# A change to a kernel

A Trainium2 kernel in raw Bass. Each change is traced through the code before it is run; then its result is given, and at the end why.

## The inputs

From the reference program:

~~~python
kernel_name = 'mk_macaron_d1_jaxref_r8_3c3bdf'
~~~

The reference program's inputs, by name, type and shape:

~~~text
L0_attn_x: float32 [1, 1024, 256]
L0_attn_Wq: float32 [256, 256]
L0_attn_bq: float32 [256]
L0_attn_Wk: float32 [256, 64]
L0_attn_bk: float32 [64]
L0_attn_Wv: float32 [256, 64]
L0_attn_bv: float32 [64]
L0_attn_Wo: float32 [256, 256]
L0_attn_bo: float32 [256]
L0_ffn_gate_w: float32 [16, 256]
L0_ffn_sgate_w: float32 [1, 256]
L0_ffn_w13: float32 [16, 352, 256]
L0_ffn_w2: float32 [16, 256, 176]
L0_ffn_shared_gate_up_w: float32 [1408, 256]
L0_ffn_shared_down_w: float32 [256, 704]
~~~

## The kernel

This version passes the check below. Parts that the changes do not touch are left out, as marked.

~~~python
import concourse.bass as bass
from concourse import mybir
from contextlib import ExitStack
F32, F16, BF16, I32 = mybir.dt.float32, mybir.dt.float16, mybir.dt.bfloat16, mybir.dt.int32
ALU, ACT, AX = mybir.AluOpType, mybir.ActivationFunctionType, mybir.AxisListType
P = 128
T, D = 1024, 256
TT = T // P
KC = D // P
NE, FE, FS = 16, 176, 704
TOPK = 4
FEXP = NE * FE
MX = FEXP // P
MT = -(-(FEXP + FS) // P)
FR = FEXP + FS - (MT - 1) * P
assert 2 * FR == P
NS = MT - MX
NX = T * 4 // P + NE - 1
FB = FE - P
WGU = 2 * KC * FE
WE_N = 2 * WGU + 4 * D
OFF_A, OFF_B = 2 * WGU, 2 * WGU + 2 * D
NST = 4
CAP = T + P
XR = D + NE + 16
PACK = 6
NG_E = 4
WC = 3 * D
NG = NE + 1
NC = 2
CH = T // NC
TPC = TT // NC
NP = TT // 2
NH, NKV, HD = 32, 8, 8
GQ = NH // NKV
QW, KW = NH * HD, NKV * HD
QKV = QW + 2 * KW
ROW = 32
GLO = P // ROW
GHI = NKV // GLO
EPS = 1e-5
WS = 64.0
NEG = -1.0e30
SCALE = HD ** -0.5
RING = 3
NA = 3
ORDER = (0, 1, 3, 4, 7, 6, 5, 2)
LEAN = {("m", 1): 0.25, ("st", 2): -0.5, ("f2b", 0): 0.25, ("q1", 2): -0.5, ("q1", 0): 1.0, ("f2b", 2): -0.5,
# ... lines 49 to 51 left out
UH = NH // GHI
AHEAD = 1
NROT = 4
LN_TILES = (TPC, 2)
LOW_POOL = (0, 1, 2, 3, 4, 5)
OUT_DVE = (3, 6)
LN_BASE = (0, 2, 6)
RINGED = ("pj", "kx", "q1", "m", "q2", "f1", "f2b", "f3")
def max_pieces(t):
    first, rest, out = min(t + 1, 4), max(t - 3, 0), []
    for h in range(0, NH, 4):
        out += [(i, 4 // first, 0, first) for i in range(h, h + 4, 4 // first)]
        if rest:
            out += [(i, 4 // rest, 4, rest) for i in range(h, h + 4, 4 // rest)]
    return out
def attention_schedule():
    PE, DVE, ACTE, POOL = range(4)
# ... lines 69 to 72 left out
    for i, t in enumerate(ORDER):
        streams[0].append(("q1", i))
        pieces = max_pieces(t)
        for n, piece in enumerate(pieces):
# ... lines 77 to 80 left out
            if (n + 1) % (len(pieces) // GHI) == 0:
# ... lines 82 to 85 left out
                else:
                    late.append(u)
    n, last = 0, None
    for i, t in enumerate(ORDER):
        for g in range(GHI):
# ... lines 91 to 158 left out
    def start(i, engine):
        e, j, cost, after, _ = queue[i][engine][at[i][engine]]
        begin = free[engine]
        if j:
            if (e, j - 1) not in ended:
                return None
            begin = max(begin, ended[e, j - 1] + 0.15)
        after = [a for a in after if a[1] >= 0]
        if j == 0 and e[0] in RINGED and len(ring) >= RING:
            after.append(ring[len(ring) - RING])
        for a in after:
            if a not in done:
                return None
            begin = max(begin, done[a])
        return begin
    while any(at[i][n] < len(queue[i][n]) for i in range(len(streams)) for n in range(4)):
        ready = []
        for i in range(len(streams)):
            for engine in range(4):
                if at[i][engine] < len(queue[i][engine]):
                    begin = start(i, engine)
                    if begin is not None:
                        lean = LEAN.get((queue[i][engine][at[i][engine]][0][0], engine), 0)
                        ready.append((begin - lean, i, engine, begin))
        _, i, engine, begin = min(ready)
        e, j, cost, _, final = queue[i][engine][at[i][engine]]
# ... lines 185 to 198 left out
def staging_jobs():
    jobs = [("S", s) for s in range(NS)]
    for g, pairs in enumerate(((0, 2, 4), (6, 8, 10), (12, 14, 16), (18, 20))):
        jobs += [("P", m) for m in pairs] + [("A", g), ("B", g)]
    return jobs + [("Q", k) for k in range(KC)] + [("V", 0)]
def expert_spans(m):
    f, out = m * P, []
    while f < (m + 1) * P:
        e, i = divmod(f, FE)
        n = min(FE - i, (m + 1) * P - f)
        out.append((e, i, f - m * P, n))
        f += n
    return out
def build(nc, x_in, w_in, gate_in, qkvo_in, bias_in, rope_in, ident_in, mask_in, out):
    ctx = ExitStack()
    with ctx:
        def sb(name, shape, dt):
            return ctx.enter_context(nc.sbuf_tensor(name, shape, dt))
        def sem(name):
            return ctx.enter_context(nc.semaphore(name))
        psum = ctx.enter_context(nc.psum_tensor("psum", [P, 8 * 512], F32))
        bank = [psum[:, 512 * i:512 * (i + 1)] for i in range(8)]
        xg_dram = nc.dram_tensor("xg_dram", (NE * CAP + P, XR), F32).ap()
        acc_dram = [[nc.dram_tensor(f"acc_dram{f}{a}", (T + P, D), F32).ap() for a in range(NA)] for f in range(2)]
# ... lines 223 to 237 left out
        xn = R1[:, 0:2048].rearrange("p (t d) -> p t d", t=TT)
        row_f = R1[:, 2048:2048 + TT * XR].rearrange("p (t n) -> p t n", t=TT)
        row_i = R1[:, 2048:2048 + TT * XR].bitcast(I32).rearrange("p (t n) -> p t n", t=TT)
        row_h = R1[:, 2048:2048 + TT * XR].bitcast(F16).rearrange("p (t n) -> p t n", t=TT)
        x_hl = row_h[:, :, 0:2 * D].rearrange("p t (a d) -> p t a d", a=2)
        cf = row_f[:, :, D:D + NE]
        token = row_i[:, :, D + NE:XR]
        v = R1[:, 0:2048].rearrange("p (s c n) -> p s c n", s=2, c=NC)
# ... lines 246 to 269 left out
        vals = sb("vals", [P, TT, NKV, 32], F32)
        early = vals[:, :, :, :].rearrange("p t g n -> p (t g n)")[:, 0:(TOPK - 1) * XR]
        early_f = early.rearrange("p (i n) -> p i n", n=XR)
        early_i = early.bitcast(I32).rearrange("p (i n) -> p i n", n=XR)
# ... lines 274 to 295 left out
        tab_p = o_tok[0:1, 128:144].bitcast(I32)
        o_hl = sb("o_hl", [P, 2, D], F16)
        oTT = sb("oTT", [P, 2, KC, P], F16)
        st = sb("st", [P, TT, 6], F32)
        mv = sb("mv", [P, TT, 2], F32)
        sd = sb("sd", [P, TT], F32)
        rs = sb("rs", [P, TT], F32)
        lg = sb("lg", [P, TT, NG], F32)
        mx = sb("mx", [P, TT], F32)
        ex = sb("ex", [P, TT, NG], F32)
        zeros2 = ex[:, :, :].rearrange("p t n -> p (t n)")[:, 0:P]
        den = sb("den", [P, TT, 2], F32)
        rden = sb("rden", [P, TT, 2], F32)
        pr = sb("pr", [P, TT, NE + TOPK], F32)
        top = sb("top", [P, TT, 8], F32)
        rest = sb("rest", [P, TT, NE + TOPK], F32)
        coef = sb("coef", [P, 4], F32)
        add_to = sb("add_to", [P, 8], I32)
        coef_of = sb("coef_of", [P, NE], F32)
        ones = sb("ones", [P, P], F16)
        below = sb("below", [P, P], F16)
        e_row = sb("e_row", [P, NE], F32)
        step128 = sb("step128", [P, TT], F32)
        index = sb("index", [P, NX + 1], F32)
        place = sb("place", [P, PACK], F32)
        s_x = [sem(f"s_x{t}") for t in range(TT)]
        s_const = sem("s_const")
        s_late = sem("s_late")
        s_w = [sem(f"s_w{i}") for i in range(NST)]
        s_dve = sem("s_dve")
        s_pool = sem("s_pool")
        s_iota = sem("s_iota")
        s_whi = sem("s_whi")
        s_wlo = sem("s_wlo")
        s_ghi = sem("s_ghi")
        s_glo = sem("s_glo")
        s_var = sem("s_var")
        s_sd = sem("s_sd")
        s_xn = sem("s_xn")
        s_xh = sem("s_xh")
        s_xl = [sem(f"s_xl{h}") for h in range(2)]
        s_xps = sem("s_xps")
        s_xT = sem("s_xT")
        s_xTd = sem("s_xTd")
        s_lg = sem("s_lg")
        s_d = sem("s_d")
        s_ex = sem("s_ex")
        s_sel = sem("s_sel")
        s_rank = sem("s_rank")
        s_rank_read = sem("s_rank_read")
        s_slot = sem("s_slot")
        s_tab = sem("s_tab")
        s_pad_src = sem("s_pad_src")
        s_tab_p = sem("s_tab_p")
        s_zero = [sem(f"s_zero{f}") for f in range(2)]
        s_token = sem("s_token")
        s_coef = sem("s_coef")
        s_scat = [sem(f"s_scat{i}") for i in range(TOPK)]
        s_pad = sem("s_pad")
        s_laid = sem("s_laid")
        s_gu = [sem(f"s_gu{c}") for c in range(NC)]
        s_sg = [sem(f"s_sg{c}") for c in range(NC)]
        s_v = [sem(f"s_v{c}") for c in range(NC)]
        s_hhi = [sem(f"s_hhi{c}") for c in range(NC)]
        s_hlo = [sem(f"s_hlo{c}") for c in range(NC)]
        s_y = [sem(f"s_y{c}") for c in range(NC)]
        s_shared = sem("s_shared")
        s_xg = [sem(f"s_xg{i}") for i in range(8)]
        s_xgp = sem("s_xgp")
        s_xgT = sem("s_xgT")
        s_gue = sem("s_gue")
        s_sge = sem("s_sge")
        s_he = sem("s_he")
        s_hhie = sem("s_hhie")
        s_hloe = sem("s_hloe")
        s_hp = sem("s_hp")
        s_hTe = sem("s_hTe")
        s_ye = sem("s_ye")
        s_ysb = sem("s_ysb")
        s_add = [sem(f"s_add{i}") for i in range(NA)]
        s_acc_first = [sem(f"s_acc_first{g}") for g in range(NP)]
        s_acc_next = [sem(f"s_acc_next{g}") for g in range(NP)]
        s_acc = [sem(f"s_acc{g}") for g in range(NP)]
        s_zero_src = sem("s_zero_src")
        s_w_zero = sem("s_w_zero")
        s_hagain = sem("s_hagain")
        s_comb = sem("s_comb")
        s_ident = sem("s_ident")
        s_out = sem("s_out")
        s_ready = sem("s_ready")
        s_swap = sem("s_swap")
        s_rot = sem("s_rot")
        s_qkhi = sem("s_qkhi")
        s_qklo = sem("s_qklo")
        s_fill = [sem(f"s_fill{i}") for i in range(RING)]
        s_free = [sem(f"s_free{i}") for i in range(RING)]
        s_m = sem("s_m")
        s_st = sem("s_st")
        s_exp = sem("s_exp")
        s_pv = sem("s_pv")
        s_oT = sem("s_oT")
        s_ohi = sem("s_ohi")
        s_olo = sem("s_olo")
        N_CONST, N_LATE = 2 * 16, 2 * 16
        jobs = staging_jobs()
        events, dve_events, act_events, pool_events = attention_schedule()
        values_done = sum(e[0] == "pv" for e in events)
        low_done = [2 * TPC + len(LOW_POOL), 2 * TPC + TT - len(LOW_POOL)]
        assert events[:2] == [("pj", 0), ("pj", 1)]
        turn = {e: n for n, e in enumerate(e for e in events if e[0] in RINGED)}
        last_m = {2 * e[2] + e[3][0] // UH: e for e in events if e[0] == "m"}
        ring_bank = [bank[4], bank[5], bank[7]]
        unit_end = {e[2]: e[1] + 1 for e in events if e[0] == "pv"}
        x_bank, gu_bank, h_bank, y_bank = bank[2:4], bank[0:2], bank[4:6], bank[6:8]
        def filled(eng, e):
            eng.wait_ge(s_fill[turn[e] % RING], turn[e] // RING + 1)
            return ring_bank[turn[e] % RING]
        def taken(eng, e):
            eng.wait_ge(s_free[turn[e] % RING], turn[e] // RING + 1)
        def lows_up_to(p):
            own = p in LOW_POOL
            return s_xl[0 if own else 1], 2 * TPC + sum((q in LOW_POOL) == own for q in range(p + 1))
        def transposed_out(eng, p):
            if p in OUT_DVE:
                eng.wait_ge(s_xTd, sum(q in OUT_DVE for q in range(p + 1)))
            else:
                eng.wait_ge(s_xT, 2 * TT + sum(q not in OUT_DVE for q in range(p + 1)))
        def free_of(e):
            return s_free[turn[e] % RING]
        def tile_rows(n, kind):
            s = n % NX
            rows, first = {F32: (row_f, early_f), F16: (row_h, early_h), I32: (row_i, early_i)}[kind]
            return first[:, s, :] if s < TOPK - 1 else rows[:, n % 8, :]
        def adds_up_to(n):
            return 16 * (n // NA + 1)
        def loads_up_to(j):
            return j // NST + 1
        def job_parts(j, part):
            kind, i = jobs[j]
            src = stage[:, j % NST, :]
            if kind == "S":
                return [(W_sh[:, part, i, :], src[:, 0:WC])]
            if kind == "Q":
                return [(qkvo_h[:, part, i, :], src[:, 0:QKV + D])]
            if kind == "V":
                return [(bias_h[0:1, part, :], src[0:1, 0:QKV + D])]
            if kind == "P":
                out = []
                for half in range(2):
                    tile = src[:, half * 2 * D:(half + 1) * 2 * D].rearrange("p (u k n) -> p k u n", u=2, k=KC)
                    for e, f, c, n in expert_spans(i + half):
                        to = W_ex[:, e, part * WGU:(part + 1) * WGU].rearrange("p (k u f) -> p k u f", k=KC, u=2)
                        out += [(to[:, k, :, f:f + n], tile[:, k, :, c:c + n]) for k in range(KC)]
                return out
            off = OFF_A if kind == "A" else OFF_B
            at = [(0, P)] if kind == "A" else [(64, FB)] if part else [(0, 64), (64, FB)]
            return [(W_ex[r:r + rows, NG_E * i:NG_E * (i + 1), off + part * D:off + (part + 1) * D],
                     src[0:rows].rearrange("p (e n) -> p e n", e=NG_E)) for r, rows in at]
        def jobs_of_position(s, c):
            counts = (1, 1, 1, 2, 2, 2, 2, 2, 2, 2, 2, 1)
            first = 1 + sum(counts[:2 * s + c])
            return range(first, first + counts[2 * s + c])
        job_of_tile = {1: 21, 3: 22, 5: 23, 7: 24, 13: 25, 15: 26, 16: 27}
        group_jobs = [max(j for j, job in enumerate(jobs) if job == ("B", g)) + 1 for g in range(NE // NG_E)]
        block = ctx.enter_context(nc.Block())
        w_rows = w_in.rearrange("m p n -> (m p) n")[:, 2 * D:3 * D]
        def load_job(eng, j):
            kind, i = jobs[j]
            to, done = stage[:, j % NST, :], s_w[j % NST]
            if kind == "S":
                eng.dma_start(to[:, 0:WC], w_in[MX + i]).then_inc(done, 16)
            elif kind == "Q":
                eng.dma_start(to[:, 0:QKV + D], qkvo_in[:, i, :]).then_inc(done, 16)
            elif kind == "V":
                eng.dma_start(to[0:1, 0:QKV + D], bias_in[0:1, :]).then_inc(done, 16)
            elif kind == "P":
                eng.dma_start(to.rearrange("p (m n) -> p m n", m=2),
                              w_in[i:i + 2, :, 0:2 * D].rearrange("m p n -> p m n")).then_inc(done, 16)
            else:
                rows = w_rows[NG_E * i * FE:NG_E * (i + 1) * FE, :].rearrange("(e f) n -> f e n", e=NG_E)
                to = to.rearrange("p (e n) -> p e n", e=NG_E)
                if kind == "A":
                    eng.dma_start(to, rows[0:P]).then_inc(done, 16)
                else:
                    eng.dma_start(to[0:FB], rows[P:FE]).then_inc(done, 16)
        @block.sync
        def _(sp):
            def load_tokens(f, s):
                n = f * NX + s
                if s == 0:
                    sp.wait_ge(s_tab, f + 1)
                    sp.wait_ge(s_pad, 16 * (NE + 1))
                if s < TOPK:
                    sp.wait_ge(s_scat[TOPK - 1 - s], 16 * TT * (f + 1))
                if n >= 8:
                    sp.wait_ge(s_xgp, n - 7)
                    sp.wait_ge(s_coef, n - 7)
                r = sp.value_load(tab_r[0:1, s:s + 1], min_val=0, max_val=NE * CAP)
                sp.dma_start(tile_rows(n, F32), xg_dram[bass.ds(r, P), :]).then_inc(s_xg[n % 8], 16)
            def fill_pads():
                sp.wait_ge(s_pad_src, 1)
                sp.dma_start(xg_dram[NE * CAP:NE * CAP + P, :], pad_f).then_inc(s_pad, 16)
                sp.wait_ge(s_tab_p, 1)
                for k in range(TOPK):
                    sp.wait_ge(s_scat[k], 16 * TT)
                for e in range(NE):
                    r = sp.value_load(tab_p[0:1, e:e + 1], min_val=0, max_val=NE * CAP - P)
                    sp.dma_start(xg_dram[bass.ds(r, P), :], pad_f).then_inc(s_pad, 16)
            def lay_pads(e):
                sp.dma_start(xg_dram[e * CAP:(e + 1) * CAP, :].rearrange("(j p) d -> p j d", p=P),
                             pad_f.unsqueeze(1).to_broadcast([P, CAP // P, XR])).then_inc(s_laid, 16)
            def clear_first(a):
                sp.dma_start(acc_dram[0][a].rearrange("(t p) d -> p t d", p=P),
                             zeros.unsqueeze(1).to_broadcast([P, TT + 1, D])).then_inc(s_zero[0], 16)
            def clear_second(i):
                a, half = i // 2, slice(i % 2 * P, (i % 2 + 1) * P)
                sp.dma_start(acc_dram[1][a][:, half].rearrange("(t p) d -> p t d", p=P),
                             zeros2.unsqueeze(1).to_broadcast([P, TT + 1, P])).then_inc(s_zero[1], 16)
            def load_sums(f):
                last = f * NX + NX - 1
                sp.wait_ge(s_ye, last + 1)
                for i, n in enumerate((last - 2, last - 1, last)):
                    sp.wait_ge(s_add[n % NA], adds_up_to(n))
                    done = (s_acc_first, s_acc_next, s_acc)[i]
                    for g in range(NP):
                        rows = acc_dram[f][n % NA][g * 2 * P:(g + 1) * 2 * P, :].rearrange("(t p) d -> p t d", p=P)
                        sp.dma_start(acc[(2, 0, 1)[i]][:, 2 * g:2 * g + 2, :], rows).then_inc(done[g], 16)
            xv = x_in.rearrange("(t p) d -> t p d", p=P)
            for t in range(TT):
                sp.dma_start(x_res[:, t, :], xv[t]).then_inc(s_x[t], 16)
                if t == TPC - 1:
                    sp.dma_start(ident[:], ident_in).then_inc(s_const, 16)
                    sp.dma_start(gate_f[:], gate_in).then_inc(s_const, 16)
                if t >= TT - 2:
                    load_job(sp, t - TT + 2)
            for j in range(2, NST):
                load_job(sp, j)
            sp.dma_start(maskf, mask_in).then_inc(s_late, 16)
            sp.dma_start(rope[:], rope_in).then_inc(s_late, 16)
            fill_pads()
            ov = out.rearrange("(t p) d -> p t d", p=P)
            for f in range(2):
                if f:
                    sp.wait_ge(s_zero_src, 1)
                    for e in range(NE):
                        sp.wait_ge(s_m, max(e, 1))
                        if e < 2 * NA:
                            clear_second(e)
                        lay_pads(e)
                for s in range(NX):
                    load_tokens(f, s)
                    if f == 0 and 3 <= s < 3 + NA:
                        clear_first(s - 3)
                load_sums(f)
            for g in range(NP):
                pair = slice(2 * g, 2 * g + 2)
                sp.wait_ge(s_comb, NP + g + 1)
                sp.dma_start(ov[:, pair, :], x_res[:, pair, :]).then_inc(s_out, 16)
            sp.wait_ge(s_out, 16 * NP)
        @block.gpsimd
        def _(pool):
            def constants():
                nc.gpsimd.iota(e_row[:], pattern=[[CAP, NE]], base=1, channel_multiplier=0,
                               allow_small_or_imprecise_dtypes=True)
                nc.gpsimd.iota(step128[:], pattern=[[P, TT]], base=0, channel_multiplier=0,
                               allow_small_or_imprecise_dtypes=True)
                nc.gpsimd.iota(index[:], pattern=[[1, NX + 1]], base=0, channel_multiplier=0,
                               allow_small_or_imprecise_dtypes=True)
                for j in range(PACK):
                    nc.gpsimd.memset(place[:, j:j + 1], float(NE ** j))
                nc.gpsimd.memset(ones[:], 1.0)
                nc.gpsimd.memset(zeros, 0.0).then_inc(s_pool, 1)
                pool.wait_ge(s_pool, 1)
                nc.gpsimd.affine_select(out=below[:], in_=ones[:], pattern=[[1, P]], compare_op=ALU.is_gt, fill=0.0,
                                        base=0, channel_multiplier=-1).then_inc(s_iota, 1)
            def attention_tiles(s):
                if s == 18:
                    pool.wait_ge(s_wlo, len(jobs))
                    nc.gpsimd.memset(kT[:, 0:NKV // 2, :].rearrange("p g n -> p (g n)").bitcast(F32), 0.0)
                elif s == 24:
                    nc.gpsimd.memset(kT[:, NKV // 2:NKV, :].rearrange("p g n -> p (g n)").bitcast(F32), 0.0)
                elif s == 28:
                    nc.gpsimd.memset(kaug[:], 0.0)
                    nc.gpsimd.memset(vals[:], 0.0).then_inc(s_pool, 1)
                elif s == 30:
                    nc.gpsimd.memset(zeros2, 0.0).then_inc(s_zero_src, 1)
                elif s == 32:
                    pool.wait_ge(s_pool, 2)
                    nc.gpsimd.memset(kaug[:, :, :, 24:26], 1.0)
                    nc.gpsimd.memset(vals[:, :, :, HD:HD + 1], 1.0).then_inc(s_ready, 1)
            def pad_rows():
                nc.gpsimd.memset(pad_f[:, 0:D + NE], 0.0)
                nc.gpsimd.iota(pad_f[:, D + NE:XR].bitcast(I32), pattern=[[0, XR - D - NE]], base=T,
                               channel_multiplier=1).then_inc(s_pad_src, 1)
            def token_numbers():
                nc.gpsimd.iota(token, pattern=[[P, TT], [0, XR - D - NE]], base=0,
                               channel_multiplier=1).then_inc(s_token, 1)
            def low_parts(r):
                for t in range(TPC):
                    if r == 1 and t == 2:
                        pool.wait_ge(s_comb, NP)
                        nc.gpsimd.memset(qaug[:, :, :, 24:32], 0.0).then_inc(s_ready, 1)
                    pool.wait_ge(s_xh, r * TT + t + 1)
                    nc.gpsimd.tensor_tensor(x_hl[:, t, 1, :], xn[:, t, :], x_hl[:, t, 0, :],
                                            ALU.subtract).then_inc(s_xl[0], 1)
            def scatter(f):
                pool.wait_ge(s_token, f + 1)
                pool.wait_ge(s_slot, f + 1)
                for h in range(2):
                    pool.wait_ge(s_xl[h], low_done[h] if f else TPC)
                if f:
                    pool.wait_ge(s_laid, 16 * NE)
                for k in reversed(range(TOPK)):
                    for t in range(TT):
                        nc.gpsimd.indirect_dma_start(
                            xg_dram, bass.IndirectOffsetOnAxis(ap=slot[:, t, k:k + 1], axis=0),
                            row_f[:, t, :], None).then_inc(s_scat[k], 16)
            def add_up(f, s):
                n = f * NX + s
                pool.wait_ge(s_ysb, n + 1)
                if s == 0:
                    pool.wait_ge(s_zero[f], 32 * NA if f else 16 * NA)
                if n >= NA:
                    pool.wait_ge(s_add[n % NA], adds_up_to(n - NA))
                nc.gpsimd.indirect_dma_start(
                    acc_dram[f][n % NA], bass.IndirectOffsetOnAxis(ap=add_to[:, n % 8:n % 8 + 1], axis=0),
                    y_sb[:, n % 4, :], None, compute_op=ALU.add).then_inc(s_add[n % NA], 16)
            constants()
            token_numbers()
            pad_rows()
            nc.gpsimd.memset(W_ex[:, :, OFF_B + D:WE_N].bitcast(F32), 0.0).then_inc(s_w_zero, 1)
            low_parts(0)
            scatter(0)
            for s in range(NX):
                add_up(0, s)
                attention_tiles(s)
            low_parts(1)
            for _, p in pool_events:
                pool.wait_ge(s_xh, 2 * TT + p + 1)
                nc.gpsimd.tensor_tensor(x_hl[:, ORDER[p], 1, :], xn[:, ORDER[p], :], x_hl[:, ORDER[p], 0, :],
                                        ALU.subtract).then_inc(s_xl[0], 1)
            token_numbers()
            scatter(1)
            for s in range(NX):
                add_up(1, s)
        @block.scalar
        def _(act):
            def weights_high(j):
                act.wait_ge(s_w[j % NST], 16 * loads_up_to(j))
                parts = job_parts(j, 0)
                for to, src in parts:
                    ins = nc.scalar.activation(to, src, ACT.Copy, scale=WS)
                ins.then_inc(s_whi, 1)
                if j >= 1 and j + NST - 1 < len(jobs):
                    act.wait_ge(s_wlo, j)
                    load_job(act, j + NST - 1)
            def layer_norm(r):
                def deviation(g):
                    act.wait_ge(s_var, LN_BASE[r] + g + 1)
                    part = slice(g * LN_TILES[r], (g + 1) * LN_TILES[r])
                    nc.scalar.activation(sd[:, part], mv[:, part, 1], ACT.Sqrt).then_inc(s_sd, 1)
                def high_part(t):
                    act.wait_ge(s_xn, r * TT + t + 1)
                    nc.scalar.activation(x_hl[:, t, 0, :], xn[:, t, :], ACT.Copy).then_inc(s_xh, 1)
                def evacuate(t):
                    act.wait_ge(s_xps, r * TT + t + 1)
                    ps = bank[t % 4][:, 0:256].bitcast(F16).rearrange("p (a k n) -> p a k n", a=2, k=KC)
                    nc.scalar.activation(xT[:, :, :, t * P:(t + 1) * P], ps, ACT.Copy).then_inc(s_xT, 1)
                deviation(0)
                for t in range(TPC):
                    high_part(t)
                    if r == 1 and t % 2:
                        deviation(t // 2 + 1)
                if r == 0:
# ... lines 670 to 680 left out
            def silu(f, s, c):
                n, rows = f * NS + s, FR if s == NS - 1 else P
                act.wait_ge(s_gu[c], n + 1)
                if n >= 1:
                    act.wait_ge(s_v[c], n)
                nc.scalar.activation(sg[0:rows, c, :], bank[c][0:rows, :], ACT.Silu,
                                     scale=1.0 / WS).then_inc(s_sg[c], 1)
            def high(f, s, c):
                n, rows = f * NS + s, FR if s == NS - 1 else P
                act.wait_ge(s_v[c], n + 1)
                if n >= 2:
                    act.wait_ge(s_y[c], n - 1)
                nc.scalar.activation(hT[0:rows, 0, s % 2, c * CH:(c + 1) * CH], v[0:rows, s % 2, c, :],
                                     ACT.Copy).then_inc(s_hhi[c], 1)
            def tokens_out(n):
                act.wait_ge(s_xgp, n + 1)
                if n >= 2:
                    act.wait_ge(s_gue, n - 1)
                nc.scalar.activation(xgT[:, n % 2, :], x_bank[n % 2][:, 0:256].bitcast(F16),
                                     ACT.Copy).then_inc(s_xgT, 1)
            def silu_expert(n):
                act.wait_ge(s_gue, n + 1)
                if n >= 2:
                    act.wait_ge(s_he, n - 1)
                nc.scalar.activation(sg_e[:, n % 2, :], gu_bank[n % 2][:, 0:FE], ACT.Silu,
                                     scale=1.0 / WS).then_inc(s_sge, 1)
            def high_expert(n):
                act.wait_ge(s_he, n + 1)
                if n >= 2:
                    act.wait_ge(s_hp, n - 1)
                nc.scalar.activation(h_hi[:, n % 2], h_e[:, n % 2, :], ACT.Copy).then_inc(s_hhie, 1)
                nc.scalar.activation(h_again[:, n % 2], h_e[:, n % 2, P:FE], ACT.Copy).then_inc(s_hagain, 1)
# ... lines 713 to 798 left out
        def _(dve):
            chain = [0]
            def link(ins):
                chain[0] += 1
                ins.then_inc(s_dve, 1)
                dve.wait_ge(s_dve, chain[0])
            def layer_norm(r):
                size = LN_TILES[r]
                def statistics(g):
# ... lines 808 to 818 left out
                    var = mv[:, g * size:(g + 1) * size, 1]
                    nc.vector.tensor_scalar(var, var, EPS, None, ALU.add).then_inc(s_var, 1)
                def normalise(t):
                    if t % size == 0:
                        g = t // size
                        dve.wait_ge(s_sd, LN_BASE[r] + g + 1)
                        part = slice(t, t + size)
                        link(nc.vector.reciprocal(rs[:, part], sd[:, part]))
                    nc.vector.tensor_scalar(xn[:, t, :], x_res[:, t, :], mv[:, t, 0:1], rs[:, t:t + 1],
                                            ALU.subtract, ALU.mult).then_inc(s_xn, 1)
                def low_part(t):
                    dve.wait_ge(s_xh, r * TT + t + 1)
                    nc.vector.tensor_tensor(x_hl[:, t, 1, :], xn[:, t, :], x_hl[:, t, 0, :],
                                            ALU.subtract).then_inc(s_xl[1], 1)
# ... lines 833 to 859 left out
            def router(f):
                dve.wait_ge(s_lg, f + 1)
                link(nc.vector.tensor_scalar(lg[:], bank[6][:, 0:TT * NG].rearrange("p (t e) -> p t e", t=TT),
                                             1.0 / WS, None, ALU.mult))
                link(nc.vector.tensor_reduce(mx[:], lg[:, :, 0:NE], axis=AX.X, op=ALU.max))
                nc.vector.tensor_tensor(lg[:, :, 0:NE], lg[:, :, 0:NE],
                                        mx[:, :].unsqueeze(2).to_broadcast([P, TT, NE]), ALU.subtract)
                nc.vector.tensor_scalar(lg[:, :, NE:NG], lg[:, :, NE:NG], -1.0, None, ALU.mult).then_inc(s_d, 1)
                nc.vector.memset(sel[:, TT, :], 0.0)
                dve.wait_ge(s_ex, f + 1)
                nc.vector.tensor_reduce(den[:, :, 0:1], ex[:, :, 0:NE], axis=AX.X, op=ALU.add)
                link(nc.vector.tensor_scalar(den[:, :, 1:2], ex[:, :, NE:NG], 1.0, None, ALU.add))
                link(nc.vector.reciprocal(rden[:], den[:]))
                link(nc.vector.tensor_tensor(pr[:, :, 0:NE], ex[:, :, 0:NE],
# ... lines 874 to 876 left out
                link(ins)
                link(nc.vector.memset(top[:, :, TOPK:8], -1.0))
                for t in range(TT):
                    ins = nc.vector.match_replace(out=rest[:, t, :], in_to_replace=top[:, t, :],
                                                  in_values=pr[:, t, :], imm_value=-1.0)
                link(ins)
                ins = nc.vector.tensor_scalar(sel[:, 0:TT, :], rest[:, :, 0:NE], 0.0, None, ALU.is_lt)
                ins.then_inc(s_sel, 1)
                dve.wait_ge(s_sel, f + 1)
                nc.vector.scalar_tensor_tensor(out=cf, in0=sel[:, 0:TT, :], scalar=0.5 / WS, in1=pr[:, :, 0:NE],
                                               op0=ALU.mult, op1=ALU.mult)
                link(nc.vector.tensor_scalar(rden[:, :, 1], rden[:, :, 1], 0.5 / WS, None, ALU.mult))
            def chosen(keys, offset):
                at = rank[:, 0:TT * NE].rearrange("p (t e) -> p t e", t=TT)
                link(nc.vector.tensor_tensor(keys, at, offset.unsqueeze(1).to_broadcast([P, TT, NE]), ALU.add))
                link(nc.vector.scalar_tensor_tensor(out=keys, in0=rest[:, :, 0:NE], scalar=0.0, in1=keys,
                                                    op0=ALU.is_lt, op1=ALU.mult))
            def slots(f):
                dve.wait_ge(s_rank, f + 1)
                ins = nc.vector.tensor_copy(rank, bank[7][:, 0:(TT + 1) * NE])
                ins.then_inc(s_rank_read, 1)
                dve.wait_ge(s_rank_read, f + 1)
                if f == 0:
                    dve.wait_ge(s_iota, 1)
                chosen(key, e_row[:])
                for t in range(TT):
                    ins = nc.vector.max(key8[:, t, :], key[:, t, :])
                link(ins)
                nc.vector.tensor_scalar(slot[:], key8[:, :, 0:TOPK], -1.0, None, ALU.add).then_inc(s_slot, 1)
            def tables(f, piece):
                count, nx = rank[:, TT * NE:(TT + 1) * NE], NX + 1
                numbers = index[:].unsqueeze(2).to_broadcast([P, nx, NE])
                if piece == 1:
                    link(nc.vector.tensor_scalar(tab_f[:, 3, 0:NE], e_row[0:1], -1.0, None, ALU.add))
                    if f == 0:
                        nc.vector.tensor_tensor(tab_p, tab_f[:, 3, 0:NE], count[0:1], ALU.add).then_inc(s_tab_p, 1)
                    link(nc.vector.tensor_tensor(over, count.unsqueeze(2).to_broadcast([P, NE, TT]),
                                                 step128[:].unsqueeze(1).to_broadcast([P, NE, TT]), ALU.is_gt))
                    link(nc.vector.tensor_reduce(tiles_e, over, axis=AX.X, op=ALU.add))
                    link(nc.vector.tensor_scalar(tiles_e, tiles_e, 1.0, None, ALU.max))
                    link(nc.vector.tensor_tensor_scan(ends, ones[:, 0:NE], tiles_e, 0.0, ALU.mult, ALU.add))
                    link(nc.vector.tensor_tensor(starts, ends, tiles_e, ALU.subtract))
# ... lines 919 to 927 left out
                else:
                    nc.vector.tensor_reduce(tab_f[:, 1, 0:nx], begun[0:1], axis=AX.X, op=ALU.add)
                    link(nc.vector.tensor_scalar(tab_f[:, 0, 0:nx], tab_f[:, 4, 0:nx], NE - 1.0, None, ALU.min))
                    numbers = tab_f[:, 0, 0:nx].rearrange("p (i j) -> p i j", j=PACK)
                    link(nc.vector.tensor_tensor(numbers, numbers, place[0:1].unsqueeze(1)
# ... lines 933 to 941 left out
            def weights_low(j):
                dve.wait_ge(s_whi, j + 1)
                for (to, src), (hi, _) in zip(job_parts(j, 1), job_parts(j, 0)):
                    if jobs[j][0] == "B":
                        hi = hi[0:FB]
                    ins = nc.vector.scalar_tensor_tensor(out=to, in0=src, scalar=WS, in1=hi, op0=ALU.mult,
                                                         op1=ALU.subtract)
                ins.then_inc(s_wlo, 1)
            def gated(f, s, c):
                n, rows = f * NS + s, FR if s == NS - 1 else P
                up = bank[c][FR:P, :] if s == NS - 1 else bank[2 + c][:, :]
                dve.wait_ge(s_sg[c], n + 1)
                if n >= 2:
                    dve.wait_ge(s_hhi[c], n - 1)
                nc.vector.scalar_tensor_tensor(out=v[0:rows, s % 2, c, :], in0=up, scalar=1.0 / WS,
                                               in1=sg[0:rows, c, :], op0=ALU.mult, op1=ALU.mult).then_inc(s_v[c], 1)
            def low(f, s, c):
                n, rows = f * NS + s, FR if s == NS - 1 else P
                dve.wait_ge(s_hhi[c], n + 1)
                nc.vector.tensor_tensor(hT[0:rows, 1, s % 2, c * CH:(c + 1) * CH], v[0:rows, s % 2, c, :],
                                        hT[0:rows, 0, s % 2, c * CH:(c + 1) * CH],
                                        ALU.subtract).then_inc(s_hlo[c], 1)
            def shared_out(f, t):
                dve.wait_ge(s_y[t // TPC], (f + 1) * NS)
                nc.vector.scalar_tensor_tensor(out=x_res[:, t, :], in0=bank[4 + t // 2][:, (t % 2) * D:(t % 2 + 1) * D],
                                               scalar=rden[:, t, 1:2], in1=x_res[:, t, :], op0=ALU.mult,
                                               op1=ALU.add).then_inc(s_shared, 1)
            def gated_expert(n):
                dve.wait_ge(s_sge, n + 1)
                if n >= 2:
                    dve.wait_ge(s_hagain, n - 1)
                nc.vector.scalar_tensor_tensor(out=h_e[:, n % 2, :], in0=gu_bank[n % 2][:, FE:2 * FE], scalar=1.0 / WS,
                                               in1=sg_e[:, n % 2, :], op0=ALU.mult, op1=ALU.mult).then_inc(s_he, 1)
            def hidden_out(n):
                dve.wait_ge(s_hp, n + 1)
                if n >= 2:
                    dve.wait_ge(s_ye, n - 1)
                nc.vector.tensor_copy(hTe[:, n % 2, :], h_bank[n % 2][:, 0:192].bitcast(F16)).then_inc(s_hTe, 1)
            def low_expert(n):
                dve.wait_ge(s_hhie, n + 1)
                nc.vector.tensor_tensor(h_lo[:, n % 2], h_e[:, n % 2, :], h_hi[:, n % 2],
                                        ALU.subtract).then_inc(s_hloe, 1)
            def coefficient(f, s):
                n = f * NX + s
                dve.wait_ge(s_xg[n % 8], 16 * (n // 8 + 1))
                if n >= 8:
                    dve.wait_ge(s_add[(n - 8) % NA], adds_up_to(n - 8))
                nc.vector.tensor_copy(add_to[:, n % 8:n % 8 + 1], tile_rows(n, I32)[:, D + NE:D + NE + 1])
                nc.vector.scalar_tensor_tensor(out=coef_of[:], in0=tile_rows(n, F32)[:, D:D + NE], scalar=1.0,
                                               in1=whose[:, s, :], op0=ALU.mult, op1=ALU.mult,
                                               accum_out=coef[:, n % 4:n % 4 + 1]).then_inc(s_coef, 1)
            def result_out(n):
                dve.wait_ge(s_ye, n + 1)
                dve.wait_ge(s_coef, n + 1)
                if n >= 4:
                    dve.wait_ge(s_add[(n - 4) % NA], adds_up_to(n - 4))
                nc.vector.tensor_scalar(y_sb[:, n % 4, :], y_bank[n % 2][:, 0:D], coef[:, n % 4:n % 4 + 1], None,
                                        ALU.mult).then_inc(s_ysb, 1)
            def add_first(f, g):
                pair = slice(2 * g, 2 * g + 2)
                dve.wait_ge(s_acc_first[g], 16 * (f + 1))
                link(nc.vector.tensor_tensor(x_res[:, pair, :], x_res[:, pair, :], acc[2][:, pair, :], ALU.add))
            def add_next(f, g):
                pair = slice(2 * g, 2 * g + 2)
                dve.wait_ge(s_acc_next[g], 16 * (f + 1))
                link(nc.vector.tensor_tensor(x_res[:, pair, :], x_res[:, pair, :], acc[0][:, pair, :], ALU.add))
            def combine(f, g):
                pair = slice(2 * g, 2 * g + 2)
                dve.wait_ge(s_acc[g], 16 * (f + 1))
                nc.vector.tensor_tensor(x_res[:, pair, :], x_res[:, pair, :], acc[1][:, pair, :],
                                        ALU.add).then_inc(s_comb, 1)
            def ffn(f):
# ... lines 1014 to 1049 left out
                for g in range(NP):
                    add_next(f, g)
            nc.vector.memset(pr[:, :, NE:NE + TOPK], -1.0)
            layer_norm(0)
            dve.wait_ge(s_w_zero, 1)
# ... lines 1055 to 1060 left out
            for e in dve_events:
                kind, t = e[0], e[1]
                if kind == "va":
# ... lines 1064 to 1072 left out
                    if t:
                        link(ins)
                        var = mv[:, :, 1] if t == 1 else mv[:, ORDER[-1]:ORDER[-1] + 1, 1]
                        nc.vector.tensor_scalar(var, var, EPS, None, ALU.add).then_inc(s_var, 1)
                elif kind == "sd":
                    dve.wait_ge(s_sd, LN_BASE[2] + t + 1)
# ... lines 1079 to 1094 left out
                elif kind == "pj":
# ... lines 1096 to 1114 left out
                    nc.vector.tensor_scalar(vals[:, t, :, 0:HD],
                                            ps[:, QW + KW:QKV].rearrange("p (h d) -> p h d", d=HD), 1.0 / WS, None,
                                            ALU.mult).then_inc(free_of(e), 1)
                    dve.wait_ge(s_swap, t + 1)
# ... lines 1119 to 1135 left out
                elif kind == "mx":
# ... lines 1137 to 1139 left out
                    if t >= 4:
# ... lines 1141 to 1143 left out
                        m_all = m_row[:]
                    link(nc.vector.tensor_scalar(qaug[:, t, h, 24], m_all, -1.0, None, ALU.mult))
                    nc.vector.scalar_tensor_tensor(out=qaug[:, t, h, 25], in0=m_all, scalar=-1.0,
                                                   in1=qaug[:, t, h, 24], op0=ALU.mult,
# ... lines 1148 to 1173 left out
        def _(pe):
            def split_product(o, stat, mov, k_parts, first=True, last=True, **kw):
                n = 0
                for k in range(k_parts):
                    for a, b in ((0, 0), (0, 1), (1, 0)):
                        ins = nc.tensor.matmul(o, stat(a, k), mov(b, k), start=first and n == 0,
                                               stop=last and n == 3 * k_parts - 1, **kw)
                        n += 1
                return ins
            def layer_norm(r, tiles=range(TT)):
                for t in tiles:
                    pe.wait_ge(s_xl[t // TPC], r * TPC + t % TPC + 1)
                    if t >= 4:
                        pe.wait_ge(s_xT, r * TT + t - 3)
                    ps = bank[t % 4][:, 0:256].bitcast(F16)
                    for a in range(2):
                        for k in range(KC):
                            q = a * KC + k
                            ins = nc.tensor.transpose(ps[:, q * P:(q + 1) * P],
                                                      x_hl[:, t, a, k * P:(k + 1) * P], ident16[:])
                    ins.then_inc(s_xps, 1)
            def gate_up(f, s, c):
                n = f * NS + s
                if f == 0:
                    pe.wait_ge(s_wlo, s + 1)
                if n >= 1:
                    pe.wait_ge(s_v[c], n)
                for u in range(1 if s == NS - 1 else 2):
                    ins = split_product(
                        bank[2 * u + c][:, :],
                        lambda a, k: W_sh[:, a, s, (2 * u + k) * P:(2 * u + k + 1) * P],
                        lambda b, k: xT[:, b, k, c * CH:(c + 1) * CH], KC)
                ins.then_inc(s_gu[c], 1)
            def down(f, s, c):
                rows = FR if s == NS - 1 else P
                pe.wait_ge(s_hlo[c], f * NS + s + 1)
                for t in range(c * TPC, (c + 1) * TPC):
                    o = bank[4 + t // 2][:, (t % 2) * D:(t % 2 + 1) * D]
                    ins = split_product(o, lambda a, k: hT[0:rows, a, s % 2, t * P:(t + 1) * P],
                                        lambda b, k: W_sh[0:rows, b, s, 2 * D:3 * D], 1,
                                        first=s == 0 and t % 2 == 0, last=s == NS - 1, skip_group_check=True)
                ins.then_inc(s_y[c], 1)
            def tokens(n):
                pe.wait_ge(s_xg[n % 8], 16 * (n // 8 + 1))
                if n >= 2:
                    pe.wait_ge(s_xgT, n - 1)
                ps = x_bank[n % 2][:, 0:256].bitcast(F16)
                for q in range(2 * KC):
                    ins = nc.tensor.transpose(ps[:, q * P:(q + 1) * P], tile_rows(n, F16)[:, q * P:(q + 1) * P],
                                              ident16[:])
                ins.then_inc(s_xgp, 1)
# ... lines 1225 to 1237 left out
            def hidden(n):
                pe.wait_ge(s_hloe, n + 1)
                pe.wait_ge(s_hagain, n + 1)
                if n >= 2:
                    pe.wait_ge(s_hTe, n - 1)
                ps = h_bank[n % 2][:, 0:192].bitcast(F16)
                nc.tensor.transpose(ps[:, 0:P], h_hi[:, n % 2, 0:P], ident16[:])
                nc.tensor.transpose(ps[:, P:2 * P], h_lo[:, n % 2, 0:P], ident16[:])
                ins = nc.tensor.transpose(ps[:, 2 * P:3 * P], h_rest[:, n % 2], ident16[:])
                ins.then_inc(s_hp, 1)
# ... lines 1248 to 1254 left out
                def rows(part, off, parts=P):
                    at = off + part * D
                    return W_ex[0:parts, bass.ds(e, 1), at:at + D].rearrange("p o n -> p (o n)")
# ... lines 1258 to 1264 left out
            def logits(t):
                return split_product(bank[6][:, t * NG:(t + 1) * NG],
                                     lambda a, k: xT[:, a, k, t * P:(t + 1) * P],
                                     lambda b, k: gate_h[:, b, k, :], KC)
            def ffn(f):
# ... lines 1270 to 1298 left out
                pe.wait_ge(s_tab, f + 1)
                expert, packed = {}, None
                for s in range(-1, NX + 2):
                    n = f * NX + s
# ... lines 1303 to 1322 left out
            def project(t, to):
                pe.wait_ge(s_xT, TT + t + 1)
                for part in range(2):
                    nc.tensor.matmul(to[:, 0:QKV], ones[0:1, :], bias_h[0:1, part, 0:QKV], start=part == 0, stop=False)
                return split_product(to[:, 0:QKV], lambda a, k: xT[:, a, k, t * P:(t + 1) * P],
                                     lambda b, k: qkvo_h[:, b, k, 0:QKV], KC, first=False)
# ... lines 1329 to 1452 left out
def kernel(L0_attn_x, L0_attn_Wq, L0_attn_bq, L0_attn_Wk, L0_attn_bk, L0_attn_Wv, L0_attn_bv, L0_attn_Wo,
           L0_attn_bo, L0_ffn_gate_w, L0_ffn_sgate_w, L0_ffn_w13, L0_ffn_w2, L0_ffn_shared_gate_up_w,
           L0_ffn_shared_down_w):
    import numpy as np
    import concourse.bacc as bacc
    from concourse.bass_utils import run_bass_kernel_spmd
    nc, arrays, shape = program_and_arrays(np, bacc, L0_attn_x, L0_attn_Wq, L0_attn_bq, L0_attn_Wk, L0_attn_bk,
                                           L0_attn_Wv, L0_attn_bv, L0_attn_Wo, L0_attn_bo, L0_ffn_gate_w,
                                           L0_ffn_sgate_w, L0_ffn_w13, L0_ffn_w2, L0_ffn_shared_gate_up_w,
                                           L0_ffn_shared_down_w)
    r = run_bass_kernel_spmd(nc, [arrays], core_ids=[0])
    return r.results[0]["out_dram"].reshape(shape)
def program_and_arrays(np, bacc, x, Wq, bq, Wk, bk, Wv, bv, Wo, bo, gate_w, sgate_w, w13, w2, sgu, sdn):
# ... lines 1466 to 1468 left out
    def lhs(rows):
        full = np.zeros((MT * P, D), f32)
        full[:len(rows)] = rows
        return full.reshape(MT, P, KC, P).transpose(0, 3, 2, 1).reshape(MT, P, D)
# ... lines 1473 to 1486 left out
    sign = np.tile(np.array([-1.0, 1.0], f32), HD // 2)
    rope = np.stack([np.cos(ang), np.sin(ang) * sign]).astype(f32).reshape(2, TT, P, HD).transpose(2, 0, 1, 3)
    ident = np.eye(P, dtype=f32)
    after = np.triu(np.full((P, P), NEG, f32), 1)
# ... lines 1491 to 1495 left out
    aps = [nc.dram_tensor(k, a.shape, F32, kind="ExternalInput").ap() for k, a in arrays.items()]
    out = nc.dram_tensor("out_dram", (T, D), F32, kind="ExternalOutput").ap()
# ... lines 1498 to 1500 left out
~~~

## The check

Each version is built for the chip and then run in the instruction-level simulator with its race detector on. The run must end, and the outputs must be finite and agree with the reference within bounds. A version can fail by a data race, a semaphore race, a deadlock, NaN or inf, wrong values, a read of memory that it has not written, or a refusal by the build. The simulator fills memory that was never written with NaN and refuses most reads of bytes that still belong to an earlier tile.

## Change 1, to the kernel above

~~~diff
--- before.py
+++ after.py
@@ -607,6 +607,10 @@
                     pool.wait_ge(s_laid, 16 * NE)
                 for k in reversed(range(TOPK)):
                     for t in range(TT):
+                        if t >= 2:
+                            pool.wait_ge(s_scat[k], 16 * (TT * f + t - 1))
+                        elif k < TOPK - 1:
+                            pool.wait_ge(s_scat[k + 1], 16 * (TT * f + TT - 1 + t))
                         nc.gpsimd.indirect_dma_start(
                             xg_dram, bass.IndirectOffsetOnAxis(ap=slot[:, t, k:k + 1], axis=0),
                             row_f[:, t, :], None).then_inc(s_scat[k], 16)
~~~

### Trace

1. The single hunk is in `scatter(f)` on the gpsimd queue, ahead of each `indirect_dma_start` into `xg_dram`. For `t >= 2` it adds a wait on `s_scat[k]` for `16 * (TT * f + t - 1)`. For `t` of 0 or 1 with `k < TOPK - 1` it adds a wait on `s_scat[k + 1]` for `16 * (TT * f + TT - 1 + t)`. Constants: `TT = 8`, `TOPK = 4`. No buffer, bank, operand or shape changes. `slot`, `row_f` and `xg_dram` are addressed as before.

2. Who increments `s_scat[k]`? Only this DMA, by `.then_inc(s_scat[k], 16)`, 8 times per f. It reaches 128 after f=0 and 256 after f=1. Nothing printed clears it.

3. Can a wait exceed what has already been issued? The order is k = 3, 2, 1, 0. For k=3, f=0: t=0 and t=1 have no wait. t=2 wants 16 with 32 issued, t=4 wants 48 with 64 issued, t=7 wants 96 with 112 issued. For k=2: t=0 wants `s_scat[3] >= 112` with 128 issued, t=1 wants 128 with 128 issued, and t=2 wants `s_scat[2] >= 16` with 32 issued. The last set, k=0, t=7, wants 96 with 112 issued. Every target is covered by DMAs already ahead in the queue.

4. The second pass, f=1: k=3, t=2 wants 16*9 = 144 with 128 + 32 = 160 issued. k=2, t=0 wants 16*15 = 240 with 256 issued, and t=1 wants 256. These are also reachable, and the DMAs themselves wait on nothing later. The sync queue's `load_tokens` waits for `16 * TT * (f + 1)`, unchanged. A hang is excluded by these counts.

5. Do the intermediate waits have one definite meaning? Take f=0, k=3, t=2. DMAs t=0 and t=1 were issued back to back with no wait between them, so both may be in flight when `s_scat[3] >= 16` is tested. The Trainium skill's DMA page says that all 16 engines post a +1 each for a SWDGE transfer, that engines finish independently, and that two DMAs in flight sharing a semaphore let an early completion of the later one fill the count. Value 16 can thus be 16 from t=0, 16 from t=1, or a mixture.

6. Does a later wait repair this? At t=3 the target is 32 while t=0, 1, 2 have been issued (48). Passing at 32 does not say which two landed. At t=7 the target is 96 with 112 issued, one short again. For k=2, t=0 the target is 112 of 128, also ambiguous. Only t=1 of k=2, 1, 0 waits for a full 128 on the previous k. So six waits of each k, plus one at t=0 for three of them, can be met by different increments: 27 per pass.

7. Might queue order fix the completion order? All these DMAs come from the gpsimd queue. The same skill page says two DMAs through the same engine and queue are not write-ordered, and only the full increment proves landing. The order of issue therefore gives no order of the increments.

8. Do the other waits in the passing code share this shape? `add_up` waits `s_add[n % NA]` up to `adds_up_to(n - NA)` before it adds to the same semaphore, so one DMA per semaphore is in flight. `s_w` is reused only after `s_wlo`, which follows the wait on the earlier load. `s_pad` is awaited at 16*17 = 272, the full sum, and `s_laid` at 256, the full sum. `s_zero[0]` is awaited at 48 from three clears, and `s_zero[1]` at 96 from six. The original `s_scat` readers wait for full totals of 128 and 256. The new waits are the first in the printed lines to stop inside a group of in-flight increments.

9. Is data harmed? The waits only throttle issue. The later DMAs of `load_tokens`, which reads `xg_dram`, and `fill_pads`, which writes it, still require all 8 scatters of a k, as before the change. Real k values go to distinct slots by `key8`, and ordering is only tightened. Neither a data race, wrong values, nor NaN follows. The operands and builder-visible instruction kinds are unchanged, so no refusal arises.

10. Weighing: the only fault is the intermediate wait on a shared DMA semaphore, first met at f=0, k=3, t=2 with target 16 and two unordered +16 increments outstanding. It is present on every schedule as a structural ambiguity, even though nothing depends on which DMA landed. The forecast is a semaphore race reported there; the remaining doubt is whether the detector treats increments of one queue as ordered.

Verdict before the run: it fails with a semaphore race (chance of passing: 17 in 100).

### Result

The version failed with a semaphore race.

~~~text
SemaphoreRace: Pool (I-1921) waits for semaphore $147 s_scat3 >= 16, which can be met by Pool (I-1915) (incremented it to 16) and also by Pool (I-1918) (incremented it to 32): on hardware the wait may pass after either.
~~~

## Trying a fix

Steps 5 and 10 found it: the message's `s_scat3 >= 16` is k=3, f=0, t=2, and I-1915 and I-1918 are the scatters t=0 and t=1. Waits must count every increment issued; full-count waits before even t supply this and allow two in flight.

~~~diff
--- before.py
+++ after.py
@@ -608,8 +608,8 @@
                 for k in reversed(range(TOPK)):
                     for t in range(TT):
-                        if t >= 2:
-                            pool.wait_ge(s_scat[k], 16 * (TT * f + t - 1))
-                        elif k < TOPK - 1:
-                            pool.wait_ge(s_scat[k + 1], 16 * (TT * f + TT - 1 + t))
+                        if t and t % 2 == 0:
+                            pool.wait_ge(s_scat[k], 16 * (TT * f + t))
+                        elif t == 0 and k < TOPK - 1:
+                            pool.wait_ge(s_scat[k + 1], 16 * TT * (f + 1))
                         nc.gpsimd.indirect_dma_start(
                             xg_dram, bass.IndirectOffsetOnAxis(ap=slot[:, t, k:k + 1], axis=0),
~~~

Before t = 2, 4 and 6 the wait counts all t scatters issued in this pass plus the earlier pass, and at t = 0 the previous k's whole total. Later increments are issued after each wait, so none can stand in for a counted one. All targets are already issued, so no deadlock arises. Readers on the sync queue keep their totals of 128 and 256. The remaining risk is a fault hidden behind the first. Chance of passing: 95 in 100.

The patched version passed the check.

The run confirms that the patched version passes the simulator's check; it was not run on a chip. The patch cures the fault. It gives up the sliding window of two: t=2 may no longer be in flight with t=1, since both scatters of a pair land before the next pair is issued. The forecast's "all t scatters issued in this pass" holds only for the scatters of the current k. Its "Waits must count every increment issued" is stricter than the rule: an issued increment that a wait leaves out is also safe when it is ordered after the increments that the wait counts. In change 1 nothing ordered the scatters that way, so here the full count was a sound choice.

## Why change 1 failed

The deciding rule comes from the Trainium skill's DMA page: the SDMA engines finish independently, so with two DMAs in flight on one semaphore a partial count does not show which has landed, and a shared queue does not order their completion.

The kernel before the change had no intermediate wait on `s_scat`; its readers waited for the full 128 or 256. Those waits remain in the failing version, so an early pass of the new wait only loosens a throttle, and no printed reader gets stale data. On the printed code only the checker objects; no chip run shows it.

The trace in hindsight. The forecast was right, by the right cause, and step 5 decided it. Recounting gives six ambiguous waits for each of four k plus three at t=0, which is 27 per pass, as step 6 says. Step 10's open doubt, whether "the detector treats increments of one queue as ordered", is settled for these scatters: it does not. Step 9's finding that data are unharmed rests on the full-total waits. The failing run does not test it, and the patched version has different waits.

To carry over. When a change adds a wait on a DMA semaphore between DMAs that increment it, compare the target with the total already issued: if less is awaited than is issued, each increment left out must be ordered after the ones counted, for instance by an earlier wait. Otherwise different completions can meet the target, and issue on one queue does not supply that order.
